# A change to a kernel

A Trainium2 kernel in raw Bass. Each change is traced through the code before it is run; then its result is given, and at the end why.

## The inputs

From the reference program:

~~~python
kernel_name = 'mk_macaron_d2_jaxref_r8_5faf2a'
~~~

The reference program's inputs, by name, type and shape:

~~~text
L0_attn_x: float32 [4, 512, 128]
L0_attn_W_DQ: float32 [128, 32]
L0_attn_W_UQ: float32 [32, 128]
L0_attn_W_QR: float32 [32, 64]
L0_attn_W_DKV: float32 [128, 32]
L0_attn_W_UK: float32 [32, 128]
L0_attn_W_UV: float32 [32, 128]
L0_attn_W_KR: float32 [128, 4]
L0_attn_W_O: float32 [128, 128]
L0_ffn_router_w: float32 [128, 8]
L0_ffn_expert_bias: float32 [8]
L0_ffn_w1: float32 [8, 128, 128]
L0_ffn_w2: float32 [8, 128, 128]
L0_ffn_w3: float32 [8, 128, 128]
L0_ffn_sw1: float32 [128, 128]
L0_ffn_sw2: float32 [128, 128]
L0_ffn_sw3: float32 [128, 128]
L1_attn_gate_W: float32 [1152, 128]
L1_attn_value_W: float32 [128, 128]
L1_attn_gamma: float32 [128]
L1_attn_beta: float32 [128]
L1_ffn_W_in: float32 [2040, 128]
L1_ffn_b_in: float32 [2040]
L1_ffn_W_out: float32 [128, 2040]
~~~

## The kernel

This version passes the check below. Parts that the changes do not touch are left out, as marked.

~~~python
from contextlib import ExitStack
import numpy as np
import concourse.bass as bass
from concourse import mybir
F32 = mybir.dt.float32
F32R = mybir.dt.float32r
BF16 = mybir.dt.bfloat16
ALU = mybir.AluOpType
ACT = mybir.ActivationFunctionType
AX = mybir.AxisListType
P = 128
NB = 4
L = 512
TT = L // P
NE = 8
NX = NE + 1
NH = 16
NPAIR = NH // 2
DL = 32
DH, DR = 8, 4
TREES = 8
DEPTH = 7
NCH = 2 * TREES
# ... lines 24 to 31 left out
PHASES = ("moe0", "attn", "moe1", "tree0", "mix", "tree1")
# ... lines 33 to 36 left out
def shape_constants():
    ident = np.eye(P, dtype=np.float32)
    before = np.broadcast_to(np.tril(np.ones((NE, NE), np.float32), -1).reshape(1, -1), (P, NE * NE))
    path = np.zeros((P, P), np.float32)
    limit = np.zeros((P, 2), np.float32)
# ... lines 42 to 52 left out
        limit[i] = 7.5 - rights, 0.5 - rights
# ... lines 54 to 65 left out
def lay_out(x):
# ... lines 67 to 96 left out
    tin = np.zeros((P, TREES, 2, P), f)
    tout = np.zeros((P, TREES, 2, P), f)
    tb = np.zeros((P, TREES, 2), f)
# ... lines 100 to 109 left out
    out["gb"] = np.tile(np.concatenate([g["L1_attn_gamma"], g["L1_attn_beta"]])[None, :], (P, 1))
# ... lines 111 to 113 left out
def macaron(nc, d, out, n_phases=6):
    with ExitStack() as ctx:
        def sb(name, shape, dt=F32):
            return ctx.enter_context(nc.sbuf_tensor(name, shape, dt))
        def sem(name):
            return ctx.enter_context(nc.semaphore(name))
        X = sb("X", [P, NB * TT, P])
        xhi = sb("xhi", [P, NB * L], F32R)
        xlo = sb("xlo", [P, NB * L], F32R)
        xn = sb("xn", [P, TT, P])
# ... lines 124 to 129 stand in the diff
        yT = sb("yT", [P, L])
        UP_A, UP_B = slice(0, 4 * P), slice(4 * P, NX * 2 * P)
        ident = sb("ident_s", [P, P])
        before = sb("before_s", [P, NE, NE])
        limit = sb("limit_s", [P, 2])
# ... lines 135 to 138 left out
        gb = sb("gb_s", [P, 2, P])
        tb = sb("tb_s", [P, NCH])
# ... lines 141 to 143 left out
        up_hi = sb("up_hi", [P, NX * 2, P], F32R)
        up_lo = sb("up_lo", [P, NX * 2, P], F32R)
# ... lines 146 to 150 left out
        tin = sb("tin_s", [P, 2, NCH * P], F32R)
        tin_hi, tin_lo = (tin[:, i, :].rearrange("p (a b) -> p a b", a=NCH) for i in range(2))
# ... lines 153 to 162 left out
        act_s = rows(0, 4)
        h_s = rows(4, 4)
# ... lines 165 to 170 left out
        tout = work[:, 16 * L:20 * L].rearrange("p (a b) -> p a b", a=NCH)
# ... lines 172 to 177 left out
        dec = sb("dec", [P, 2, L], BF16)
        ck_x = sb("ck_x", [P, L])
        v_aug = sb("v_aug", [P, TT, NH, 32])
        QS = sb("QS", [P, NPAIR, L], F32R)
        KS = sb("KS", [P, NPAIR, L], F32R)
        avT = sb("avT", [P, L])
        rden = sb("rden", [P, TT, 4])
# ... lines 185 to 191 stand in the diff
        q_rows, k_rows = (nc.dram_tensor(k + "_rows", (2, 2, DH + DR, NH, L), F32, kind="Internal").ap() for k in "qk")
        g_rows = nc.dram_tensor("g_rows", (2, NB, NE, L), F32, kind="Internal").ap()
        bank = ctx.enter_context(nc.psum_tensor("bank", [P, 8, L], F32))
        psO, psT, psR, psG = 4, 5, 6, 7
        psH = psG
        GATE_BANKS = 0, 1, psG
        s_x = [sem(f"x_loaded_{b}") for b in range(NB)]
        s_const = sem("consts_loaded")
        s_up = [sem("first_up_loaded"), sem("up_loaded")]
        s_router, s_moe = sem("router_loaded"), sem("moe_consts_loaded")
        s_down = sem("down_loaded")
        s_g = sem("gates_in_dram")
        s_G = [sem(f"gates_loaded_{k}") for k in range(NE // 2)]
        s_tout = sem("tout_loaded")
        s_raw = {k: sem(k + "_raw_loaded") for k in ("attw", "tin", "mixw")}
        s_rows, s_rope = sem("qk_rows_in_dram"), sem("rope_rows_in_dram")
        s_slots = [sem("first_pairs_loaded"), sem("last_pairs_loaded")]
# ... lines 209 to 215 stand in the diff
        w_ready = {k: sem(k + "_split") for k in ("up", "router", "down", "attw", "tin", "mixw", "path", "tout")}
        setup_v, setup_p = sem("vector_setup"), sem("pool_setup")
        S = {}
        for ph in PHASES:
            kind = ph[:-1] if ph[-1].isdigit() else ph
            names = {
                "moe": ("gate_ps", "up_ps", "silu", "sg", "h", "h_hi", "h_lo", "down", "lg_ps",
                        "r_exp_in", "r_exp", "r_chain", "ghl", "ghl_ps", "gT"),
                "attn": ("w_ps", "prep_ps", "q_hi", "q_lo", "k_hi", "k_lo", "rope_cos", "rope_sin", "rot", "rot_hi", "rot_lo",
# ... lines 225 to 231 stand in the diff
            for p, name in enumerate(PHASES[:n_phases]):
                yield p, name
        def wait_apart(eng, s, value):
            eng.wait_ge(s, value)
            eng.nop(nofuse=True)
        def over_batches(p, body):
            more = p < n_phases - 1
            for b in range(NB):
                body(b, b == NB - 1, b == 0 or more)
        def summed(p, b):
            q = p - 1 if b == 0 else p
            if q < 0 or (q != p and PHASES[q] == "attn"):
                return None
            return "mix" if PHASES[q] == "mix" else "y"
        def after_mix(p, b):
            return p > 0 and PHASES[p - 1] == "mix" and b == 0
# ... lines 248 to 253 stand in the diff
                return (*(t[:].rearrange("p a b -> p (a b)") for t in (down_hi, down_lo)), down_raw)
            if name == "tin":
                c = slice(k * L, (k + 1) * L)
                return tin[:, 0, c], tin[:, 1, c], tin_raw[:, c]
            if name == "tout":
                return QS[:, k, :], KS[:, k, :], work[:, (16 + k) * L:(17 + k) * L]
            c = slice(k * L, min((k + 1) * L, 10 * P))
            return mix_w[:, c], mix_w[:, 10 * P + c.start:10 * P + c.stop], raw[:, c]
        def before_of(b):
            return (b + NB - 1) % NB
        block = ctx.enter_context(nc.Block())
        @block.sync
        def _(sp):
            def load_x(b):
                sp.dma_start(X[:, TT * b:TT * (b + 1), :], d["x"][b].rearrange("(c p) d -> p c d", p=P)).then_inc(s_x[b], 16)
# ... lines 269 to 284 left out
            def gates_out(m, b):
# ... lines 286 to 289 left out
                for k in range(NE // 2):
# ... lines 291 to 295 left out
                    sp.dma_start(tin[:, :, k * L:(k + 1) * L].bitcast(F32), rows).then_inc(s_G[k], 16)
            gates_out(0, 0)
            sp.wait_ge(w_ready["up"], 2)
# ... lines 299 to 312 left out
            def slots_in(b, half):
# ... lines 314 to 320 left out
                for j in range(2):
                    q, k = (rows[b % 2].rearrange("x d (j s) l -> j (x d) s l", j=2)[j][:, s4, :] for rows in (q_rows, k_rows))
                    r = 64 * j
                    for dst, src in ((QS[r:r + 2 * n, s4, :], q), (QS[r + 2 * n:r + 3 * n, s4, :], q[0:n]),
                                     (KS[r:r + n, s4, :], k[0:n]), (KS[r + n:r + 3 * n, s4, :], k)):
                        sp.dma_start(dst.bitcast(F32), src).then_inc(s_slots[half], 16)
# ... lines 327 to 331 left out
            if n_phases > 2:
# ... lines 333 to 338 left out
                sp.wait_ge(w_ready["tout"], PIECES["tout"])
                sp.dma_start(tin_raw, d["tin"]).then_inc(s_raw["tin"], 16)
                gates_out(1, 3)
            base = NB * (n_phases - 1)
            for b in range(NB):
                sp.wait_ge(x_new, base + b + 1)
                sp.dma_start(out[b].rearrange("(c p) d -> p c d", p=P), X[:, TT * b:TT * (b + 1), :]).then_inc(s_out, 16)
            sp.wait_ge(s_out, 16 * NB)
        @block.gpsimd
        def _(pool):
# ... lines 349 to 354 stand in the diff
            pool.wait_ge(setup_p, 3)
            nc.gpsimd.memset(v_aug[:, :, :, DH:DH + 1], 1.0).then_inc(setup_p, 1)
            rstd_of(0)
            def weights_low(name, k):
                pool.wait_ge(w_hi[name], k + 1)
                hi, lo, src = weight_pieces(name, k)
                nc.gpsimd.tensor_tensor(lo, src, hi.bitcast(F32), ALU.subtract).then_inc(w_ready[name], 1)
            def rotated(b):
# ... lines 363 to 365 left out
                nc.gpsimd.tensor_tensor(lgT[:], ck_x[:], lgT[:], ALU.add).then_inc(s["rot"], 1)
# ... lines 367 to 371 left out
            for p, ph in phases():
                s = S[ph]
                n0 = NB * (p + 1)
                if ph.startswith("moe"):
                    def hidden_low(b, i):
                        j = NX * b + i
                        pool.wait_ge(s["h_hi"], j + 1)
                        pool.wait_ge(s["down"], at_least(j - LAG + 1))
                        nc.gpsimd.tensor_tensor(node_lo[j % LAG], h_s[:, j % 4, :], node_hi[j % LAG].bitcast(F32), ALU.subtract).then_inc(s["h_lo"], 1)
# ... lines 381 to 403 left out
                    if p == 0:
                        rotated(1)
                        pool.wait_ge(s_late, 128)
                        nc.gpsimd.tensor_copy(path[:], path_raw).then_inc(w_ready["path"], 1)
# ... lines 408 to 410 left out
                elif ph == "attn":
                    def body(b, last, renorm):
                        if renorm:
                            rstd_of(NB * (p + 1) + b - 1)
                            pool.wait_ge(ln_xn, NB * (p + 1) + b)
# ... lines 416 to 420 left out
                elif ph == "mix":
                    def mixture_rstd(b):
                        if b == 0:
                            return
                        pool.wait_ge(S["mix"]["l_eps"], b)
                        nc.gpsimd.tensor_tensor(rstd[:], veps[:], mhalf[:], ALU.pow).then_inc(S["mix"]["l_rstd"], 1)
                    def body(b, last, renorm):
                        pool.wait_ge(s["v_wrap"], b + 1)
                        for i, g in enumerate((2, 5, 8)):
                            if i == 1:
                                mixture_rstd(b)
                            pool.wait_ge(s["gate"], 9 * b + g + 1)
                            pool.wait_ge(s["summed"], at_least(6 * b + 2 * i - 4))
                            sh = PADV + SHIFTS[g]
                            nc.gpsimd.tensor_tensor(prod_p[:, i, :], act_s[:, g % 3, :], vpad[:, sh:sh + L], ALU.mult).then_inc(s["prod_p"], 1)
                        if renorm:
                            rstd_of(NB * (p + 1) + b - 1)
                    over_batches(p, body)
                else:
# ... lines 440 to 455 stand in the diff
        def _(act):
            def copy(dst, src, **kw):
                return nc.scalar.activation(dst, src, ACT.Copy, **kw)
# ... lines 459 to 464 stand in the diff
                copy(yT[:], bank[:, bk, :], scale=scale).then_inc(y_sb, 1)
            def tail_copy(p, b):
                first = b == 0
                q = PHASES[p - 1] if first else PHASES[p]
                if (first and p == 0) or q == "attn":
                    return
                if q == "mix":
                    y_copy(NB * (p + 1) + b - 1, S[q]["summed"], 6 * (NB if first else b), psG, 1.0)
                    return
                done, per = (S[q]["down"], NX) if q.startswith("moe") else (S[q]["outp"], NCH)
                y_copy(NB * (p + 1) + b - 1, done, per * (NB if first else b))
            def up_high(k, cols):
                act.wait_ge(s_up[k], 16)
                copy(up_hi[:].rearrange("p a b -> p (a b)")[:, cols], raw[:, cols]).then_inc(w_hi["up"], 1)
# ... lines 479 to 481 left out
            def weights_T(sM, b, bk=psR):
                act.wait_ge(sM["ghl_ps"], b + 1)
                act.wait_ge(s_g, 16 * (b + (NB if sM is S["moe1"] else 0)))
                copy(gT[:], bank[:, bk, :]).then_inc(sM["gT"], 1)
            def weights_high(name, k):
                act.wait_ge(*{"down": (s_down, 16), "tin": (s_raw["tin"], 16), "tout": (s_tout, 16), "mixw": (s_raw["mixw"], 16)}[name])
                if name == "tin":
                    act.wait_ge(S["moe1"]["sg"], NE * (NB - 1) + 2 * k + 2)
                hi, lo, src = weight_pieces(name, k)
                copy(hi, src).then_inc(w_hi[name], 1)
            def attw_high(k, bk=psR):
                m = slice(0, 3) if k == 0 else slice(3, 5)
                act.wait_ge(S["attn"]["w_ps"], k + 1)
                copy(attw_hi[:, m, :], bank[:, bk, 0:(3 - k) * P].rearrange("p (a b) -> p a b", b=P)).then_inc(w_hi["attw"], 1)
            def queries_high(b, bk=psT):
                act.wait_ge(S["attn"]["prep_ps"], 4 * b + 3)
                act.wait_ge(s_rows, 64 * b)
                copy(q_hi, bank[:, bk, :]).then_inc(S["attn"]["q_hi"], 1)
            def keys_high(b, bk=psT):
                act.wait_ge(S["attn"]["prep_ps"], 4 * b + 4)
                copy(k_hi, bank[:, bk, :]).then_inc(S["attn"]["k_hi"], 1)
            def rot_high(b):
                act.wait_ge(S["attn"]["rot"], b + 1)
                act.wait_ge(s_rope, 64 * b)
                copy(r_hi, lgT[:]).then_inc(S["attn"]["rot_hi"], 1)
            for p, ph in phases():
                s = S[ph]
                n0 = NB * (p + 1)
                if ph.startswith("moe"):
                    ahead = p + 1 == A and p < n_phases - 1
                    def hidden_high(b, i):
# ... lines 513 to 518 left out
                        act.wait_ge(s["down"], at_least(j - LAG + 1))
                        copy(node_hi[j % LAG], h_s[:, j % 4, :]).then_inc(s["h_hi"], 1)
                    def body(b, last, renorm):
                        first = b == 0
                        r0 = 3 if first and p == 0 else 0
                        for i in range(NX):
                            j = NX * b + i
                            act.wait_ge(s["gate_ps"], j + 1)
                            if i == 0:
                                act.wait_ge(s["h"], at_least(j - 3))
# ... lines 529 to 571 left out
                elif ph == "attn":
                    def av_copy(i):
                        act.wait_ge(s["av"], i + 1)
                        act.wait_ge(s["avt_ps"], i)
                        copy(avT[:], bank[:, psR, :]).then_inc(s["avT"], 1)
                    def att_copy(b):
                        act.wait_ge(s["att_ps"], b + 1)
                        copy(attT[:], bank[:, psH, :]).then_inc(s["attT"], 1)
                    def exp(b, pr, part):
                        act.wait_ge(s[("av0", "av")[part]], at_least(4 * b + pr // 2 - 1))
                        act.wait_ge(s["scores"], 2 * (NPAIR * b + pr) + part + 1)
                        banks = slice(0, 2) if part == 0 else slice(2, 5)
                        nc.scalar.activation(pb[:, pr % 4, banks.start * L:banks.stop * L], bank[:, banks, :].rearrange("p a l -> p (a l)"),
                                             ACT.Exp, scale=QK_SCALE).then_inc(s["exp"], 1)
                    def body(b, last, renorm):
                        first = b == 0
                        for pr in range(NPAIR):
# ... lines 589 to 600 left out
                            if pr == 0 and b > 0 and more:
                                x_high(n0 + b - 2, before_of(b - 1), psH)
                            if pr == (1 if first else 2):
                                act.wait_ge(s["v_ps"], b + 1)
                                act.wait_ge(s["av"], 4 * b)
                                copy(v_aug[:, :, :, 0:DH], bank[:, psH, :].rearrange("p (t h e) -> p t h e", t=TT, h=NH)).then_inc(s["v_sb"], 1)
# ... lines 607 to 611 left out
                    tail_copy(p, 0)
                    more = p < n_phases - 1
                    act.wait_ge(w_ready["path"], 1)
                    over_batches(p, body)
                    av_copy(4 * NB - 2)
                    if more:
                        x_high(n0 + NB - 2, NB - 2, psH)
# ... lines 619 to 652 stand in the diff
                        if first:
                            tail_copy(p, b)
                        act.wait_ge(s["v_ps"], b + 1)
                        act.wait_ge(s["prod_v"], 6 * b)
                        act.wait_ge(s["prod_p"], 3 * b)
                        copy(vpad[:, PADV:PADV + L], bank[:, psO, :]).then_inc(s["v_sb"], 1)
                        act.wait_ge(s["v_sb"], b + 1)
                        copy(vpad[:, 0:PADV], vpad[:, L:L + PADV])
                        copy(vpad[:, L + PADV:], vpad[:, PADV:2 * PADV]).then_inc(s["v_wrap"], 1)
                        for g in range(9):
# ... lines 663 to 671 left out
                            nc.scalar.activation(act_s[:, g % 3, :], bank[:, g % 3, :], ACT.Sigmoid).then_inc(s["gate"], 1)
# ... lines 673 to 679 left out
            if PHASES[n_phases - 1] not in ("attn", "mix"):
                last = S[PHASES[n_phases - 1]]
                done, count = (last["down"], NX * NB) if "down" in last else (last["outp"], NCH * NB)
                y_copy(NB * (n_phases + 1) - 1, done, count)
        @block.vector
        def _(dve):
            V = nc.vector
            def statistics(n, b):
                for c in range(TT):
                    i = V.bn_stats(stats[:, c, :], X[:, bass.ds(b * TT + c, 1), :])
                i.then_inc(ln_stat, 1)
            def normalise(n, b):
                statistics(n, b)
                aggregate(n)
            def aggregate(n):
                wait_apart(dve, ln_stat, n + 1)
                dve.wait_ge(ln_xn, n)
                for c in range(TT):
# ... lines 698 to 703 stand in the diff
                dve.wait_ge(xn_ps, n)
                for c in range(TT):
                    i = V.tensor_scalar(xn[:, c, :].rearrange("p (o d) -> p o d", o=1), X[:, bass.ds(b * TT + c, 1), :], mv[:, c, 0:1], rstd[:, c:c + 1],
                                        ALU.subtract, ALU.mult)
                i.then_inc(ln_xn, 1)
            def x_low(n, b, bk=psT):
                dve.wait_ge(x_hi_ready, n + 1)
                V.tensor_tensor(xlo[:, bass.ds(b * L, L)], bank[:, bk, :], xhi[:, bass.ds(b * L, L)].bitcast(F32),
                                ALU.subtract).then_inc(x_lo_ready, 1)
            def add_y(n, b, src, done, count):
                dve.wait_ge(done, count)
                dst = X[:, bass.ds(b * TT, TT), :]
                V.tensor_tensor(dst, dst, src, ALU.add).then_inc(x_new, 1)
                wait_apart(dve, x_new, n - NB + 1)
            def tok(bk):
                return bank[:, bk, :].rearrange("p (c d) -> p c d", c=TT)
            def mixture_stats(lb):
                m = S["mix"]
# ... lines 722 to 732 stand in the diff
                dve.wait_ge(m["l_rstd"], lb + 1)
                for c in range(TT):
# ... lines 735 to 742 stand in the diff
            def tail_stats(p, b):
# ... lines 744 to 749 stand in the diff
            def tail_add(p, b, renorm, bk=psT):
                kind = summed(p, b)
                n = NB * (p + 1) + b - 1
                if kind is None:
                    return
                if kind == "mix":
                    add_y(n, before_of(b), ln2[:], y_ps, n - NB + 1)
                else:
                    add_y(n, before_of(b), tok(bk), y_ps, n - NB + 1)
                if renorm:
                    normalise(n, before_of(b))
            def up_low(k, cols):
                dve.wait_ge(w_hi["up"], k + 1)
                V.tensor_tensor(up_lo[:].rearrange("p a b -> p (a b)")[:, cols], raw[:, cols], up_hi[:].bitcast(F32).rearrange("p a b -> p (a b)")[:, cols],
                                ALU.subtract).then_inc(w_ready["up"], 1)
            KR = 9
            def router_1(sM, b, bk):
                dve.wait_ge(sM["lg_ps"], b + 1)
                lg = bank[:, bk, 0:TT * NE].rearrange("p (c e) -> p c e", c=TT)
                V.tensor_reduce(rsum[:, 0, :], lg, AX.X, ALU.max).then_inc(sM["r_chain"], 1)
                dve.wait_ge(sM["r_chain"], KR * b + 1)
                V.tensor_tensor(rt[:, 1], lg, rsum[:, 0, :].unsqueeze(2).to_broadcast([P, TT, NE]), ALU.subtract).then_inc(sM["r_exp_in"], 1)
            def router_2(sM, b, part):
# ... lines 773 to 792 left out
                else:
# ... lines 794 to 796 left out
                    V.scalar_tensor_tensor(ghl[:, :, 0:NE], rt[:, 5], 2.0, rt[:, 3], ALU.is_lt, ALU.mult).then_inc(sM["ghl"], 1)
            def attw_low(k, bk=psR):
                m = slice(0, 3) if k == 0 else slice(3, 5)
                dve.wait_ge(w_hi["attw"], k + 1)
                V.tensor_tensor(attw_lo[:, m, :], bank[:, bk, 0:(3 - k) * P].rearrange("p (a b) -> p a b", b=P), attw_hi[:, m, :].bitcast(F32),
                                ALU.subtract).then_inc(w_ready["attw"], 1)
# ... lines 803 to 816 left out
            for p, ph in phases():
                s = S[ph]
                n0 = NB * (p + 1)
                if ph.startswith("moe"):
                    ahead = p + 1 == A and p < n_phases - 1
                    def body(b, last, renorm):
                        first = b == 0
                        chain = n0 + b - 2
                        for i in range(NX):
                            if first and p == 0:
                                if i == 1:
# ... lines 828 to 831 left out
                                    hi, lo, src = weight_pieces("down", 0)
# ... lines 833 to 916 left out
                elif ph == "attn":
# ... lines 918 to 928 left out
                    def heads(i, g):
# ... lines 930 to 933 left out
                        V.tensor_tensor(att[:, :, 4 * g:4 * g + 4, :], o[:, :, :, 0:DH],
                                        rden[:].unsqueeze(3).to_broadcast([P, TT, 4, DH]), ALU.mult).then_inc(s["att"], 1)
                    def body(b, last, renorm):
                        first = b == 0
                        for pr in range(NPAIR):
# ... lines 939 to 950 left out
                            if pr == 6:
                                tail_add(p, b, renorm, psH)
# ... lines 953 to 961 left out
                    more = p < n_phases - 1
                    over_batches(p, body)
                    if more:
                        x_low(n0 + NB - 2, NB - 2, psH)
                    heads(4 * NB - 2, 2)
# ... lines 967 to 1001 stand in the diff
                        first = b == 0
                        dve.wait_ge(s["v_wrap"], b + 1)
                        for i, g in enumerate((0, 1, 3, 4, 6, 7)):
                            j = 6 * b + i
# ... lines 1006 to 1008 left out
                            if i % 2 == 0:
                                dve.wait_ge(s["summed"], at_least(6 * b + 2 * k - 5))
                            dst = prod_v[:, k, :] if i % 2 == 0 else prod_v2[:, k % 2, :]
                            V.tensor_tensor(dst, act_s[:, g % 3, :], vpad[:, sh:sh + L], ALU.mult).then_inc(s["prod_v"], 1)
                            if i % 2:
                                dve.wait_ge(s["prod_v"], 6 * b + i + 1)
                                V.tensor_tensor(prod_v[:, k, :], prod_v[:, k, :], dst, ALU.add).then_inc(s["pair_v"], 1)
                            if i == 2:
                                tail_stats(p, b)
# ... lines 1018 to 1029 left out
        def _(pe):
            mm = nc.tensor.matmul
            def xpose(dst, src):
                return nc.tensor.transpose(dst, src, ident[:])
            def three(dst, whi, wlo, b):
                hi, lo = xhi[:, bass.ds(b * L, L)], xlo[:, bass.ds(b * L, L)]
                mm(dst, whi, hi, start=True, stop=False)
                mm(dst, whi, lo, start=False, stop=False)
                return mm(dst, wlo, hi, start=False, stop=True)
            def xn_T(n, bk=psT):
                pe.wait_ge(ln_xn, n + 1)
                pe.wait_ge(x_lo_ready, n)
                for c in range(TT):
                    i = xpose(bank[:, bk, c * P:(c + 1) * P], xn[:, c, :])
                i.then_inc(xn_ps, 1)
            def tail_T(p, b, renorm, bk=psT):
                if summed(p, b) == "y":
                    y_T(NB * sum(q != "attn" for q in PHASES[:p]) + b, NB * (p + 1) + b - 1, renorm, bk)
            def y_T(m, n, renorm, bk=psT):
                pe.wait_ge(y_sb, m)
                pe.wait_ge(x_new, n - NB)
                if renorm:
                    pe.wait_ge(x_lo_ready, n)
                for c in range(TT):
                    i = xpose(bank[:, bk, c * P:(c + 1) * P], yT[:, c * P:(c + 1) * P])
                i.then_inc(y_ps, 1)
            pe.wait_ge(s_const, 16)
            free = {psT: None, psH: None, psR: None}
            ysb = 0
            def router_mm(sM, b, n, bk=psR):
                pe.wait_ge(x_hi_ready, n)
                pe.wait_ge(x_lo_ready, n)
                pe.wait_ge(sM["gT"], b)
                hi, lo = router_hi[:, 0:NE], router_lo[:, 0:NE]
                for c in range(TT):
                    at = slice(b * L + c * P, b * L + (c + 1) * P)
                    dst = bank[:, bk, c * NE:(c + 1) * NE]
# ... lines 1067 to 1102 left out
            for p, ph in phases():
# ... lines 1104 to 1177 left out
                elif ph == "attn":
# ... lines 1179 to 1226 left out
                    def batch_values(b):
                        shared(s["v_sb"], b + 1)
                        hi, lo = (attw[:, 4, :] for attw in (attw_hi, attw_lo))
                        for c in range(TT):
                            at = slice(b * L + c * P, b * L + (c + 1) * P)
                            dst = bank[:, psH, c * P:(c + 1) * P]
# ... lines 1233 to 1236 left out
                    def body(b, last, renorm):
                        first = b == 0
                        for pr in range(NPAIR):
                            nb, npr = (b, pr + 1) if pr < NPAIR - 1 else (b + 1, 0)
                            nxt = not (last and pr == NPAIR - 1)
# ... lines 1242 to 1287 left out
                    pe.wait_ge(y_sb, ysb)
                    pe.wait_ge(x_lo_ready, n0 - 1)
                    scores(0, 0, 1)
                    over_batches(p, body)
                    if more:
                        shared(x_lo_ready, n0 + NB - 1, psH)
                        xn_T(n0 + NB - 2, psH)
# ... lines 1295 to 1301 left out
                    heads_T(4 * NB - 1)
                    att_T(NB - 1)
                    if more:
                        expert(S["moe1"], 0, 1)
# ... lines 1306 to 1363 stand in the diff
                        if j == 0:
                            pe.wait_ge(y_sb, ysb + b)
                        if j % 2:
                            pe.wait_ge(s["prod_p"], 3 * b + j // 2 + 1)
                            src = prod_p[:, j // 2, :]
                        else:
                            pe.wait_ge(s["pair_v"], 3 * b + j // 2 + 1)
                            src = prod_v[:, j // 2, :]
                        for c in range(TT):
                            ins = mm(bank[:, psG, c * P:(c + 1) * P], src[:, c * P:(c + 1) * P], ident[:],
                                     start=(j == 0 and c == 0), stop=(j == 5 and c == TT - 1))
                        ins.then_inc(s["summed"], 1)
                    def body(b, last, renorm):
                        pe.wait_ge(x_lo_ready, NB * p + b + 1)
                        if b == 0:
                            pe.wait_ge(y_sb, ysb)
                        else:
                            pe.wait_ge(s["v_sb"], b)
                        three(bank[:, psO, :], mix_hi[:, 0, :], mix_lo[:, 0, :], b).then_inc(s["v_ps"], 1)
                        for g in range(9):
                            pe.wait_ge(s["gate"], 9 * b + max(g - 2, 0))
                            three(bank[:, g % 3, :], mix_hi[:, g + 1, :], mix_lo[:, g + 1, :], b).then_inc(s["gate_ps"], 1)
# ... lines 1386 to 1393 left out
                    pe.wait_ge(w_ready["mixw"], PIECES["mixw"])
# ... lines 1395 to 1412 left out
~~~

## The check

Each version is built for the chip and then run in the instruction-level simulator with its race detector on. The run must end, and the outputs must be finite and agree with the reference within bounds. A version can fail by a data race, a semaphore race, a deadlock, NaN or inf, wrong values, a read of memory that it has not written, or a refusal by the build. The simulator fills memory that was never written with NaN and refuses most reads of bytes that still belong to an earlier tile.

## Change 1, to the kernel above

~~~diff
--- before.py
+++ after.py
@@ -124,6 +124,8 @@
         stats = sb("stats", [P, TT, 6])
         mv = sb("mv", [P, TT, 2])
         veps = sb("veps", [P, TT])
+        nmean = sb("nmean", [P, TT])
+        shift = sb("shift", [P, TT])
         rstd = sb("rstd", [P, TT])
         mhalf = sb("mhalf", [P, TT])
         warm = sb("warm", [P, 1])
@@ -185,7 +187,9 @@
         att = sb("att", [P, TT, NH, DH])
         attT = yT
         tout_hi, tout_lo = (t[:, 0:4, :].rearrange("p a (c d) -> p (a c) d", c=4) for t in (QS, KS))
-        node_hi, node_lo = ([t[:, 4 + i, :] for i in range(4)] for t in (KS, QS))
+        node_hi, node_lo = ([t[:, 4 + i, :] for i in range(4)] + [u[:, 4 * i:4 * i + 4, :].rearrange("p a b -> p (a b)") for i in range(2)]
+                            for t, u in ((KS, up_hi), (QS, up_lo)))
+        NODES = len(node_hi)
         gates = [tin[:, e % 2, (e // 2) * L:(e // 2 + 1) * L].bitcast(F32) for e in range(NE)]
         vpad = v_aug[:].rearrange("p t h e -> p (t h e)")[:, 0:L + 2 * PADV]
         ln2 = ck_x[:].rearrange("p (c d) -> p c d", c=TT)
@@ -209,7 +213,7 @@
         s_late = sem("late_consts_loaded")
         s_out = sem("out_stored")
         x_new = sem("x_new")
-        ln_stat, ln_agg, ln_eps, ln_rstd, ln_xn = (sem("ln_" + k) for k in ("stat", "agg", "eps", "rstd", "xn"))
+        ln_stat, ln_agg, ln_eps, ln_rstd, ln_shift, ln_xn = (sem("ln_" + k) for k in ("stat", "agg", "eps", "rstd", "shift", "xn"))
         xn_ps, x_hi_ready, x_lo_ready = sem("xn_transposed"), sem("x_hi_ready"), sem("x_lo_ready")
         y_sb, y_ps = sem("y_in_sbuf"), sem("y_token_major")
         w_hi = {k: sem(k + "_hi_ready") for k in ("up", "attw", "down", "tin", "tout", "mixw")}
@@ -225,7 +229,7 @@
                          "v_ps", "v_sb", "half", "scores", "exp", "clip", "av0", "av", "avT", "avt_ps", "rden", "att", "att_ps", "attT"),
                 "tree": ("logit_ps", "silu", "dec", "cnt", "mask", "h_hi", "h_lo", "outp"),
                 "mix": ("v_ps", "v_sb", "v_wrap", "gate_ps", "gate", "prod_v", "pair_v", "prod_p", "summed",
-                        "l_stat", "l_agg", "l_eps", "l_rstd", "l_g"),
+                        "l_stat", "l_agg", "l_eps", "l_rstd", "l_shift", "l_g"),
             }[kind]
             S[ph] = {n: sem(f"{ph}_{n}") for n in names}
         def phases():
@@ -248,6 +252,9 @@
         def at_least(value):
             return max(value, 0) if isinstance(value, int) else value
         A = PHASES.index("attn")
+        def shifts(n):
+            t0, t1 = (NB * (PHASES.index(k) + 1) - 1 for k in ("tree0", "tree1"))
+            return min(n - t0 + 1, NB) if n < t1 else NB + 1
         PIECES = {"tin": 4, "tout": 4, "mixw": 3, "down": 1}
         def weight_pieces(name, k):
             if name == "down":
@@ -349,6 +356,9 @@
             def rstd_of(n):
                 pool.wait_ge(ln_eps, n + 1)
                 nc.gpsimd.tensor_tensor(rstd[:], veps[:], mhalf[:], ALU.pow).then_inc(ln_rstd, 1)
+            def shift_of(n):
+                pool.wait_ge(ln_rstd, n + 1)
+                nc.gpsimd.tensor_tensor(shift[:], nmean[:], rstd[:], ALU.mult).then_inc(ln_shift, 1)
             nc.gpsimd.memset(mhalf[:], -0.5).then_inc(setup_p, 1)
             nc.gpsimd.memset(ghl[:], 0.0).then_inc(setup_p, 1)
             nc.gpsimd.memset(v_aug[:], 0.0).then_inc(setup_p, 1)
@@ -440,16 +450,21 @@
                     if ph.startswith("tree"):
                         def body(b, last, renorm):
                             for t in range(TREES):
-                                if t == 1 and after_mix(p, b):
-                                    mixture_rstd(NB)
-                                if t == (1 if b == 0 and not after_mix(p, b) else 3):
-                                    if renorm:
-                                        rstd_of(NB * (p + 1) + b - 1)
-                                for i in (2 * t, 2 * t + 1):
-                                    pool.wait_ge(s["h_hi"], NCH * b + i + 1)
-                                    pool.wait_ge(s["outp"], at_least(NCH * b + i - 3))
-                                    nc.gpsimd.tensor_tensor(node_lo[i % 4], h_s[:, i % 4, :], node_hi[i % 4].bitcast(F32),
+                                if after_mix(p, b):
+                                    if t == 2:
+                                        mixture_rstd(NB)
+                                        pool.wait_ge(S["mix"]["l_rstd"], NB)
+                                        nc.gpsimd.tensor_tensor(shift[:], nmean[:], rstd[:], ALU.mult).then_inc(S["mix"]["l_shift"], 1)
+                                elif t == (1 if final else 4) and (not final or b == 1):
+                                    n = n0 - 1 if final else n0 + b - 1
+                                    rstd_of(n)
+                                    shift_of(n)
+                                for j in (NCH * b + 2 * t, NCH * b + 2 * t + 1):
+                                    pool.wait_ge(s["h_hi"], j + 1)
+                                    pool.wait_ge(s["outp"], at_least(j - NODES + 1))
+                                    nc.gpsimd.tensor_tensor(node_lo[j % NODES], h_s[:, j % 4, :], node_hi[j % NODES].bitcast(F32),
                                                             ALU.subtract).then_inc(s["h_lo"], 1)
+                        final = p == n_phases - 1
                         over_batches(p, body)
                         continue
         @block.scalar
@@ -459,6 +474,14 @@
             def x_high(n, b, bk=psT):
                 act.wait_ge(xn_ps, n + 1)
                 copy(xhi[:, bass.ds(b * L, L)], bank[:, bk, :]).then_inc(x_hi_ready, 1)
+            def scaled_shifted(dst, src, c):
+                return nc.scalar.activation(dst, src, ACT.Identity, scale=rstd[:, c:c + 1], bias=shift[:, c:c + 1])
+            def normalised(n, b):
+                act.wait_ge(ln_shift, shifts(n))
+                act.wait_ge(xn_ps, n)
+                for c in range(TT):
+                    i = scaled_shifted(xn[:, c, :], X[:, b * TT + c, :], c)
+                i.then_inc(ln_xn, 1)
             def y_copy(n, done, count, bk=psO, scale=0.5):
                 act.wait_ge(done, count)
                 act.wait_ge(y_ps, n - NB)
@@ -619,34 +642,49 @@
                     av_copy(4 * NB - 1)
                     att_copy(NB - 1)
                 elif ph.startswith("tree"):
+                    final = p == n_phases - 1
+                    def leaf_or_node(b, t):
+                        for i in (2 * t, 2 * t + 1):
+                            j = NCH * b + i
+                            act.wait_ge(s["logit_ps"], j + 1)
+                            act.wait_ge(s["mask"], at_least(j - 3))
+                            nc.scalar.activation(act_s[:, j % 4, :], bank[:, j % 4, :], ACT.Silu, bias=tb[:, i:i + 1]).then_inc(s["silu"], 1)
+                    def nodes_high(b, t):
+                        for j in (NCH * b + 2 * t, NCH * b + 2 * t + 1):
+                            act.wait_ge(s["mask"], j + 1)
+                            act.wait_ge(s["outp"], at_least(j - NODES + 1))
+                            act.wait_ge(s["h_lo"], at_least(j - NODES + 1))
+                            copy(node_hi[j % NODES], h_s[:, j % 4, :]).then_inc(s["h_hi"], 1)
                     def body(b, last, renorm):
                         first = b == 0
+                        late = after_mix(p, b)
                         if first:
                             tail_copy(p, b)
-                        for i in range(NCH):
-                            act.wait_ge(s["logit_ps"], NCH * b + i + 1)
-                            act.wait_ge(s["mask"], at_least(NCH * b + i - 3))
-                            nc.scalar.activation(act_s[:, i % 4, :], bank[:, i % 4, :], ACT.Silu,
-                                                 bias=tb[:, i:i + 1]).then_inc(s["silu"], 1)
-                            if i > 1:
-                                node_high(b, i - 2)
-                            elif not first:
-                                node_high(b - 1, NCH - 2 + i)
-                            if i == 0 and after_mix(p, b):
+                            leaf_or_node(0, 0)
+                        for t in range(TREES):
+                            nb, nt = (b, t + 1) if t < TREES - 1 else (b + 1, 0)
+                            if not first and t == (3 if final and b == 1 else 2):
+                                tail_copy(p, b)
+                            if t == 6 and not final:
+                                normalised(n0 + b - 1, before_of(b))
+                            if not (last and t == TREES - 1):
+                                leaf_or_node(nb, nt)
+                            nodes_high(b, t)
+                            if late and t == 0:
                                 x_high(n0 - 2, NB - 2)
-                            if i == 3 and not first:
-                                tail_copy(p, b)
-                            if i == 11 and renorm:
+                            if late and t == 4:
+                                act.wait_ge(S["mix"]["l_shift"], 1)
+                                for c in range(TT):
+                                    i = scaled_shifted(ln2[:, c, :], yT[:, c * P:(c + 1) * P], c)
+                                i.then_inc(y_ps, 1)
+                            if final and b == 1 and t == 2:
+                                normalised(n0 - 1, NB - 1)
+                            if final and b == 1 and t == 3:
+                                x_high(n0 - 1, NB - 1)
+                            if t == 6 and not final:
                                 x_high(n0 + b - 1, before_of(b))
-                    def node_high(b, i):
-                        act.wait_ge(s["mask"], NCH * b + i + 1)
-                        act.wait_ge(s["outp"], at_least(NCH * b + i - 3))
-                        act.wait_ge(s["h_lo"], at_least(NCH * b + i - 3))
-                        copy(node_hi[i % 4], h_s[:, i % 4, :]).then_inc(s["h_hi"], 1)
                     act.wait_ge(s_late, 128)
                     over_batches(p, body)
-                    for i in (NCH - 2, NCH - 1):
-                        node_high(NB - 1, i)
                 elif ph == "mix":
                     def body(b, last, renorm):
                         first = b == 0
@@ -698,6 +736,7 @@
                     i = V.bn_aggr(mv[:, c, :], stats[:, c, :])
                 i.then_inc(ln_agg, 1)
                 dve.wait_ge(ln_agg, n + 1)
+                V.tensor_scalar(nmean[:], mv[:, :, 0], -1.0, None, ALU.mult)
                 V.tensor_scalar(veps[:], mv[:, :, 1], EPS, None, ALU.add).then_inc(ln_eps, 1)
             def normalised(n, b):
                 dve.wait_ge(ln_rstd, n + 1)
@@ -722,11 +761,14 @@
                 for c in range(TT):
                     i = V.bn_stats(stats[:, c, :], yT[:, c * P:(c + 1) * P])
                 i.then_inc(m["l_stat"], 1)
+            def mixture_aggregate(lb):
+                m = S["mix"]
                 wait_apart(dve, m["l_stat"], lb + 1)
                 for c in range(TT):
                     i = V.bn_aggr(mv[:, c, :], stats[:, c, :])
                 i.then_inc(m["l_agg"], 1)
                 dve.wait_ge(m["l_agg"], lb + 1)
+                V.tensor_scalar(nmean[:], mv[:, :, 0], -1.0, None, ALU.mult)
                 V.tensor_scalar(veps[:], mv[:, :, 1], EPS, None, ALU.add).then_inc(m["l_eps"], 1)
             def mixture_norm(lb):
                 m = S["mix"]
@@ -735,8 +777,13 @@
                     i = V.tensor_scalar(ln2[:, c, :], yT[:, c * P:(c + 1) * P], mv[:, c, 0:1], rstd[:, c:c + 1],
                                         ALU.subtract, ALU.mult)
                 i.then_inc(y_ps, 1)
+                mixture_gamma(lb)
+                mixture_beta(lb)
+            def mixture_gamma(lb):
                 dve.wait_ge(y_ps, NB * (PHASES.index("mix")) + lb + 1)
-                V.tensor_tensor(ln2[:], ln2[:], gb[:, 0, :].unsqueeze(1).to_broadcast([P, TT, P]), ALU.mult).then_inc(m["l_g"], 1)
+                V.tensor_tensor(ln2[:], ln2[:], gb[:, 0, :].unsqueeze(1).to_broadcast([P, TT, P]), ALU.mult).then_inc(S["mix"]["l_g"], 1)
+            def mixture_beta(lb):
+                m = S["mix"]
                 dve.wait_ge(m["l_g"], 2 * lb + 1)
                 V.tensor_tensor(ln2[:], ln2[:], gb[:, 1, :].unsqueeze(1).to_broadcast([P, TT, P]), ALU.add).then_inc(m["l_g"], 1)
                 dve.wait_ge(m["l_g"], 2 * lb + 2)
@@ -744,6 +791,8 @@
                 if summed(p, b) == "mix":
                     wait_apart(dve, y_sb, NB * sum(q != "attn" for q in PHASES[:p]) + b)
                     mixture_stats(NB - 1 if PHASES[p] != "mix" else b - 1)
+                    if PHASES[p] == "mix":
+                        mixture_aggregate(b - 1)
             def tail_norm(p, b):
                 if summed(p, b) == "mix":
                     mixture_norm(NB - 1 if PHASES[p] != "mix" else b - 1)
@@ -967,35 +1016,58 @@
                     heads(4 * NB - 1, 3)
                     add_y(n0 + NB - 1, NB - 1, tok(psH), y_ps, NB * (p + 1))
                 elif ph.startswith("tree"):
+                    final = p == n_phases - 1
+                    def decide(b, t):
+                        dve.wait_ge(s["logit_ps"], NCH * b + 2 * t + 1)
+                        dve.wait_ge(s["cnt"], at_least(TREES * b + t - 1))
+                        V.tensor_scalar(dec[:, t % 2, :], bank[:, 2 * t % 4, :], tb[:, 2 * t:2 * t + 1], 0.0, ALU.add, ALU.is_gt).then_inc(s["dec"], 1)
                     def body(b, last, renorm):
                         first = b == 0
                         late = after_mix(p, b)
+                        n, xb = n0 + b - 1, before_of(b)
                         if late:
                             normalised(n0 - 2, NB - 2)
+                        if first:
+                            decide(0, 0)
                         for t in range(TREES):
-                            if t == 1 and late:
-                                x_low(n0 - 2, NB - 2)
-                            if late and t == 1:
-                                tail_stats(p, b)
-                            if late and t == 2:
-                                tail_norm(p, b)
-                            if t == (1 if first and not late else 3):
-                                tail_add(p, b, renorm)
-                            if t == 5 and renorm:
-                                normalised(n0 + b - 1, before_of(b))
-                            if t == 6 and renorm:
-                                x_low(n0 + b - 1, before_of(b))
-                            i = 2 * t
-                            dve.wait_ge(s["silu"], NCH * b + i + 1)
-                            dve.wait_ge(s["cnt"], at_least(TREES * b + t - 1))
-                            V.tensor_scalar(dec[:, t % 2, :], bank[:, i % 4, :], tb[:, i:i + 1], 0.0, ALU.add, ALU.is_gt).then_inc(s["dec"], 1)
+                            if late:
+                                if t == 2:
+                                    tail_stats(p, b)
+                                if t == 3:
+                                    mixture_aggregate(NB - 1)
+                                if t == 5:
+                                    mixture_gamma(NB - 1)
+                                if t == 6:
+                                    mixture_beta(NB - 1)
+                                if t == 7:
+                                    tail_add(p, b, False)
+                            else:
+                                if t == (6 if final and b == 1 else 3):
+                                    tail_add(p, b, False)
+                                if not final and t == 4:
+                                    statistics(n, xb)
+                                if not final and t == 5:
+                                    aggregate(n)
+                                if final and b == 1 and t == 0:
+                                    statistics(n0 - 1, NB - 1)
+                                if final and b == 1 and t == 1:
+                                    aggregate(n0 - 1)
+                            nb, nt = (b, t + 1) if t < TREES - 1 else (b + 1, 0)
+                            if not (last and t == TREES - 1):
+                                decide(nb, nt)
                             for c in range(2):
-                                j = NCH * b + i + c
+                                j = NCH * b + 2 * t + c
                                 dve.wait_ge(s["silu"], j + 1)
                                 dve.wait_ge(s["cnt"], TREES * b + t + 1)
-                                dve.wait_ge(s["h_lo"], at_least(NCH * b + i + c - 3))
-                                V.scalar_tensor_tensor(h_s[:, (i + c) % 4, :], bank[:, 6 + t % 2, :], limit[:, c:c + 1],
-                                                       act_s[:, (i + c) % 4, :], ALU.is_lt, ALU.mult).then_inc(s["mask"], 1)
+                                dve.wait_ge(s["h_lo"], at_least(j - 3))
+                                V.scalar_tensor_tensor(h_s[:, j % 4, :], bank[:, 6 + t % 2, :], limit[:, c:c + 1],
+                                                       act_s[:, j % 4, :], ALU.is_lt, ALU.mult).then_inc(s["mask"], 1)
+                            if late and t == 0:
+                                x_low(n0 - 2, NB - 2)
+                            if final and b == 1 and t == 4:
+                                x_low(n0 - 1, NB - 1)
+                            if not final and t == 7:
+                                x_low(n, xb)
                     over_batches(p, body)
                 elif ph == "mix":
                     def body(b, last, renorm):
@@ -1306,58 +1378,63 @@
                     output(NB - 1)
                     pe.wait_ge(*free[psH])
                 elif ph.startswith("tree"):
-                    def logits(b, i):
-                        pe.wait_ge(s["silu"], at_least(NCH * b + i - 3))
-                        if i % 2 == 0:
-                            pe.wait_ge(s["dec"], at_least(TREES * b + i // 2 - 1))
-                        if b == 0 and i % 4 == 0:
-                            pe.wait_ge(w_ready["tin"], i // 4 + 1)
-                        three(bank[:, i % 4, :], tin_hi[:, i, :], tin_lo[:, i, :], b).then_inc(s["logit_ps"], 1)
+                    final = p == n_phases - 1
+                    def logits(b, t):
+                        for i in (2 * t, 2 * t + 1):
+                            pe.wait_ge(s["silu"], at_least(NCH * b + i - 3))
+                            if i % 2 == 0:
+                                pe.wait_ge(s["dec"], at_least(TREES * b + t - 1))
+                            if b == 0 and i % 4 == 0:
+                                pe.wait_ge(w_ready["tin"], i // 4 + 1)
+                            three(bank[:, i % 4, :], tin_hi[:, i, :], tin_lo[:, i, :], b).then_inc(s["logit_ps"], 1)
                     def count(b, t):
                         pe.wait_ge(s["dec"], TREES * b + t + 1)
                         if after_mix(p, b) and t == 0:
                             pe.wait_ge(y_sb, ysb)
                         pe.wait_ge(s["mask"], at_least(NCH * b + 2 * t - 2))
                         mm(bank[:, 6 + t % 2, :], path[:], dec[:, t % 2, :], start=True, stop=True).then_inc(s["cnt"], 1)
-                    def out_mm(b, i):
-                        pe.wait_ge(s["h_hi"], NCH * b + i + 1)
-                        if i == 0:
-                            pe.wait_ge(y_sb, ysb + b)
-                        mm(bank[:, psO, :], tout_hi[:, i, :], node_hi[i % 4], start=(i == 0), stop=False)
-                        mm(bank[:, psO, :], tout_lo[:, i, :], node_hi[i % 4], start=False, stop=False)
-                        pe.wait_ge(s["h_lo"], NCH * b + i + 1)
-                        mm(bank[:, psO, :], tout_hi[:, i, :], node_lo[i % 4], start=False, stop=(i == NCH - 1)).then_inc(s["outp"], 1)
+                    def tree_out(k):
+                        if k < 0:
+                            return
+                        b, t = divmod(k, TREES)
+                        for i in (2 * t, 2 * t + 1):
+                            j = NCH * b + i
+                            pe.wait_ge(s["h_hi"], j + 1)
+                            if i == 0:
+                                pe.wait_ge(y_sb, ysb + b)
+                            mm(bank[:, psO, :], tout_hi[:, i, :], node_hi[j % NODES], start=(i == 0), stop=False)
+                            mm(bank[:, psO, :], tout_lo[:, i, :], node_hi[j % NODES], start=False, stop=False)
+                            pe.wait_ge(s["h_lo"], j + 1)
+                            mm(bank[:, psO, :], tout_hi[:, i, :], node_lo[j % NODES], start=False, stop=(i == NCH - 1)).then_inc(s["outp"], 1)
                     def body(b, last, renorm):
                         first = b == 0
                         if first:
                             pe.wait_ge(x_lo_ready, NB * p + 1)
                             logits(0, 0)
-                            logits(0, 1)
                         for t in range(TREES):
                             nb, nt = (b, t + 1) if t < TREES - 1 else (b + 1, 0)
-                            nxt = not (last and t == TREES - 1)
-                            if nxt and nt == 0:
-                                pe.wait_ge(x_lo_ready, NB * p + b + 2)
-                            if nxt:
-                                logits(nb, 2 * nt)
                             count(b, t)
-                            if nxt:
-                                logits(nb, 2 * nt + 1)
+                            if not (last and t == TREES - 1):
+                                if nt == 0:
+                                    pe.wait_ge(x_lo_ready, NB * p + b + 2)
+                                logits(nb, nt)
                             if t == 0 and after_mix(p, b):
                                 xn_T(n0 - 2)
-                            if t == (0 if first else 2):
-                                tail_T(p, b, renorm)
-                            if t == 5 and renorm:
+                            if t == (5 if final and b == 1 else 2):
+                                if final and b:
+                                    pe.wait_ge(x_lo_ready, n0)
+                                tail_T(p, b, not final)
+                            if t == 3 and final and b == 1:
+                                xn_T(n0 - 1)
+                            if t == 6 and not final:
                                 xn_T(n0 + b - 1)
-                            if t or not first:
-                                for i in (2 * t - 2, 2 * t - 1):
-                                    out_mm(b if t else b - 1, i % NCH)
+                            tree_out(TREES * b + t - 2)
                     pe.wait_ge(w_ready["path"], 1)
                     pe.wait_ge(w_ready["tout"], PIECES["tout"])
                     pe.wait_ge(s_late, 128)
                     over_batches(p, body)
-                    for i in (NCH - 2, NCH - 1):
-                        out_mm(NB - 1, i)
+                    for k in (TREES * NB - 2, TREES * NB - 1):
+                        tree_out(k)
                     ysb += NB
                 elif ph == "mix":
                     def add_product(b, j):
~~~

### Trace

1. Diff in order.
 - New `nmean`, `shift` [P, TT], 16 bytes per partition each.
 - `node_hi`/`node_lo` grow from 4 to 6 slots; slots 4 and 5 lie in `up_hi`/`up_lo`, rows 0:4 and 4:8.
 - New semaphores `ln_shift`, `l_shift`; helper `shifts(n)`.
 - Pool: `shift_of`; tree body reordered, `% NODES`.
 - ACT: `scaled_shifted`, `normalised`; tree body normalises tokens and the last mixture batch.
 - DVE: `nmean` written before `veps`; mixture functions split; tree body uses `decide`, which waits on `logit_ps` instead of `silu`.
 - PE: logits by pair, output matmuls two trees behind.

2. Slots. For i=0, `u[:, 0:4, :]` flattens to 512 F32R columns; i=1 takes 4:8. `up_hi` has 18 rows, so both fit. Do moe1 matmuls still read them? ACT first writes slot 4 at tree0 j=4, after `logit_ps` from tree0. Matmuls complete in program order (the Trainium skill, TensorE page), so moe1's up matmuls are over. The constant `LAG` is not printed; `j % LAG` indexes a longer list than before.

3. Slot reuse. At j=6 ACT writes slot 0 after `outp` ≥ 1 and `h_lo` ≥ 1: the PE's last use of j=0 and Pool's read are done. At j=63 both waits are 58, which covers j=57, the same slot 3. Pool's `node_lo` waits for `outp` likewise. `h_s[:, j % 4]` is guarded by `h_lo` ≥ j-3. This is closed by numbers.

4. `nmean` has no increment. Its write precedes the `veps` write, which increments `ln_eps`. VectorE is strict FIFO, and the next op starts after the drain, so `ln_eps` covers both. The mean is read after `dve.wait_ge(ln_agg, n + 1)`. Can DVE overwrite `nmean` while Pool multiplies? `aggregate(n)` waits `ln_xn` ≥ n, and ACT raises that only after `ln_shift`. In tree1 the order runs `l_shift`, ACT's `y_ps`, `mixture_gamma`, then `aggregate(23)`. Both orders hold.

5. Shift counts. `tree0` gives t0=15 and `tree1` t1=23. In tree0 n = 15..18, so `shifts` gives 1..4; Pool runs `shift_of` four times at t=4. For n=23 it gives 5, and Pool's fifth is at b=1, t=1. n=19..22 stay on DVE. Every wait has its increment.

6. tree0, b=0 as a schedule. Pool at t=4 waits for `ln_eps` 16, raised by DVE at t=5. DVE's masks j=8, 9 need `h_lo` 5 and 6; Pool has made 8. DVE reaches t=5. ACT at t=6 normalises, with the bank for t=6 already activated at t=5. PE at t=6 issues `logits(0, 7)` before `xn_T(15)`, ACT copies at the end of t=6, and DVE's `x_low` closes t=7. PE's entry to batch 1 needs `x_lo_ready` 14; no cycle arises. For b=1, `y_T` needs `x_lo_ready` 16, so psT is drained.

7. tree1, b=0. DVE's `normalised(22)` feeds `xn_T` at PE t=0; ACT copies after masks 1 and 2, then DVE does `x_low`. `tail_stats` is at t=2, `mixture_aggregate(3)` at t=3. Pool blocks at t=2 for `l_eps` 4 with `h_lo` at 4; DVE's j=4, 5 need only 1 and 2. ACT at t=4 writes `ln2`, `y_ps` becomes 20, and `mixture_gamma(3)` waits for 16+3+1=20. `tail_add` follows at t=7. No block here.

8. tree1, b=1. Statistics at t=0, aggregate at t=1, Pool t=1, ACT `normalised(23, 3)` at t=2, raising `ln_xn` to 24. PE's `tree_out(8)` at t=2 waits `y_sb` ysb+1, raised by ACT at t=3. Does ACT reach t=3? It needs `logit_ps` for t=3 (PE issued before `tree_out`), masks 21 and 22, and `outp` 16; `tree_out(7)` ran at PE t=1. It does. PE t=3 transposes `xn`; ACT t=3 reads psT, DVE t=4 reads it, PE t=5 waits `x_lo_ready` 24 before `y_T` writes it. `tail_add` at t=6 waits `y_ps` 21. ACT's batch 2 copy waits `y_ps` 21 before replacing `yT`. The last `tree_out` trips are k=30, 31, so all 32 pairs run and `outp` ends at 64.

9. Shared increments. `ln_xn` comes from DVE and ACT; `y_ps` from DVE, ACT and PE. For 23 to 24, ACT stands behind `aggregate(23)`, which waited for 23. For `y_ps` 19 to 20, ACT stands behind `l_eps` 4, which DVE raised after its own 19; PE's 21 waits on `x_new` 20. Increments are ordered.

10. Operands. `ACT.Identity` computes scale times x plus bias with [P, 1] pointers; both sit in SBUF. `x*rstd - mean*rstd` equals the old expression up to rounding. Pool's product touches SBUF only. `nmean`, `rstd` and `shift` are written before first read.

11. Logit banks. Does PE overwrite a bank in use? For i=10 it waits `silu` ≥ 7 and `dec` ≥ 4: ACT and DVE have both read bank 2's i=6. Count banks wait `mask` ≥ 2t-2, the two masks of tree t-2. Closed for writes.

12. Read against read. The old DVE read waited `silu` ≥ i+1. Now `decide` waits for `logit_ps` ≥ 2t+1 instead, and ACT's Silu waits for the same count on bank 2t % 4. At tree 0 both may read bank 0 at once. The Trainium skill (PSUM page) says ScalarE and VectorE reads of one bank and quadrant collide on the chip, reads included. Both accesses are reads, so no bytes depend on their order; a detector that pairs a write with another access finds none. Whether the detector also counts paired reads is not settled by the printed check, and this remains the exposed place.

13. Weighing. Slots, counts and cross-engine chains close. The riskiest new data access is ACT writing `xn` and `ln2`, closed by `act.wait_ge(xn_ps, n)` and the `l_shift` chain. The only open concern is the unordered pair of bank reads in step 12, which could be reported as a bank conflict. With no write involved, a pass is forecast, with real doubt held for B.

Verdict before the run: it passes the check (chance of passing: 62 in 100).

### Result

The version failed with a data race.

~~~text
PsumBankConflict: PSUM bank conflict (core 0): DVE READ(bank) and the earlier Activation READ(bank) both use PSUM bank 0, partitions 0-31, and nothing orders them: the earlier instruction is Activation instruction #301 and engine DVE is only synchronized with Activation instructions through #298.
Prior Instruction I-1866 : ACT Activation wait:S[tree0_mask]>=0 out=[dt.float32@work_set:[[10240, 128], [1, 512]]] in=[dt.float32@bank_set:[[4096, 128], [1, 512]], dt.float32@tb_s_set:[[16, 128], [1, 1]], 1, 0] func=ActivationFunctionType.Silu  update:S[tree0_silu]++1
Current Instruction I-4417 : DVE TensorScalarPtr wait:S[tree0_cnt]>=0 out=[dt.bfloat16@dec_set:[[1024, 128], [1, 512]]] in=[dt.float32@bank_set:[[4096, 128], [1, 512]], dt.float32@tb_s_set:[[16, 128], [1, 1]], 0] op0=AluOpType.add reverse0=False op1=AluOpType.is_gt reverse1=False apply_transpose=False is_tensor_scalar_addr=False is_scalar_tensor_tensor=False is_tensor_tensor_scan=False negate_second_output=False  update:S[tree0_dec]++1
~~~

## Trying a fix

Step 12 found it: in `PsumBankConflict`, DVE's `decide(0, 0)` and Activation #301, the Silu of j=0, both read bank 0, while DVE is synchronized through #298. The repair must order each decision after its Silu; `silu` at 2t+1 does so for every call.

~~~diff
--- before.py
+++ after.py
@@ -1019,5 +1019,5 @@
                     final = p == n_phases - 1
                     def decide(b, t):
-                        dve.wait_ge(s["logit_ps"], NCH * b + 2 * t + 1)
+                        dve.wait_ge(s["silu"], NCH * b + 2 * t + 1)
                         dve.wait_ge(s["cnt"], at_least(TREES * b + t - 1))
                         V.tensor_scalar(dec[:, t % 2, :], bank[:, 2 * t % 4, :], tb[:, 2 * t:2 * t + 1], 0.0, ALU.add, ALU.is_gt).then_inc(s["dec"], 1)
~~~

The Silu of j=2t raises `silu` to 2t+1, so `decide` now follows the only other reader of its bank, and PE's `dec` wait orders the next write. The new risk is a cycle: ACT activates tree t+1 before `nodes_high` of tree t and needs masks only through tree t-1, which DVE has made. The normalising and `tail_copy` stops also draw on earlier DVE work. A later fault, hidden so far in tree1 or left-out aliases, remains possible. Chance of passing: 85 in 100.

The patched version passed the check.

The run confirms that one wait on `silu` removes the conflict and that no deadlock follows in the simulator; it was not run on a chip. The patch cures the fault. It gives up the overlap of each decision with its even channel's Silu, and puts back the wait that the change removed. `decide` still runs one tree ahead. The try's "must" is too strict: a Silu that waited for its decision would also keep the two reads apart, and the patch takes the order that the kernel had before. The passing run reports nothing else in the tree code.

## Why change 1 failed

The deciding rule, in the message and the Trainium skill's PSUM page, is that reads by two engines of one bank and quadrant conflict when nothing orders them. By that page an overlap on a chip raises `PSUM_COLLISION` and mostly returns wrong data. Before the change, `dve.wait_ge(s["silu"], NCH * b + i + 1)` put DVE's decision behind the Silu on the same bank.

The trace in hindsight. Step 12 found the exact pair, bank 0 at tree 0, and then misjudged it: "Both accesses are reads, so no bytes depend on their order". It had just cited the PSUM page for reads colliding, but that page also says colliding readers mostly get wrong data. The printed check does not limit its detector to pairs with a write, so assuming a detector that pairs only writes with other accesses had no support. Equal waits of `logit_ps` ≥ 1 on both engines and the removed `silu` wait were enough to forecast a failure. Step 13 repeats the error in "With no write involved, a pass is forecast".

Step 4 leans on the VectorE drain to cover `nmean`; the VectorE page says the drain is no data-visibility fence. The better ground is that `ln_eps` is raised by the later of two instructions in one in-order queue, a pattern that `statistics` already uses; the patched version keeps those lines and passes. The slot, shift and semaphore counts in steps 3, 5, 7 and 8 recount correctly.

To carry over. When a change moves a PSUM read's wait from another reader's semaphore to the producer's, check whether two engines can now read the same bank and quadrant together; on trn2 two such reads conflict with no write involved.
